# A change to a kernel

A Trainium2 kernel in raw Bass. Each change is traced through the code before it is run; then its result is given, and at the end why.

## The inputs

From the reference program:

~~~python
kernel_name = 'mk_gnn_resnorm_d4_gnn_r16_b71bc1'
~~~

The reference program's inputs, by name, type and shape:

~~~text
x: float32 [6250, 128]
src: int32 [106250]
dst: int32 [106250]
L0_gnn_lin_w: float32 [128, 128]
L0_gnn_lin_b: float32 [128]
L0_gnn_weight: float32 [3, 128, 128]
L0_gnn_w_ih: float32 [384, 128]
L0_gnn_w_hh: float32 [384, 128]
L0_gnn_b_ih: float32 [384]
L0_gnn_b_hh: float32 [384]
L1_gnn_hyperedge_weight: float32 [6250]
L1_gnn_W: float32 [128, 128]
L1_gnn_b: float32 [128]
L1_gnn_gamma: float32 [128]
L1_gnn_beta: float32 [128]
L2_gnn_kernel: float32 [128, 128]
L2_gnn_kernel1: float32 [128, 128]
L2_gnn_kernel2: float32 [128, 128]
L2_gnn_gamma: float32 [128]
L2_gnn_beta: float32 [128]
L3_gnn_We1: float32 [256, 128]
L3_gnn_be1: float32 [128]
L3_gnn_We2: float32 [128, 128]
L3_gnn_be2: float32 [128]
L3_gnn_Wn1: float32 [256, 128]
L3_gnn_bn1: float32 [128]
L3_gnn_Wn2: float32 [128, 128]
L3_gnn_bn2: float32 [128]
~~~

## The kernel

This version passes the check below. Parts that the changes do not touch are left out, as marked.

~~~python
import math
from contextlib import ExitStack
import concourse.bass as bass
from concourse import mybir
F32 = mybir.dt.float32
F32R = mybir.dt.float32r
F16 = mybir.dt.float16
BF16 = mybir.dt.bfloat16
I32 = mybir.dt.int32
I16 = mybir.dt.int16
U8 = mybir.dt.uint8
ALU = mybir.AluOpType
ACT = mybir.ActivationFunctionType
AX_X = mybir.AxisListType.X
P = 128
N = 6250
E = 106250
NB = (N + P - 1) // P
NBP = 52
NP = NBP * P
CB = 2
CN = CB * P
NODE_ITERS = NP // (2 * CN)
NC = 2 * NODE_ITERS
EC = 832
# ... lines 26 to 31 left out
W = 132
# ... lines 33 to 38 left out
ST = 250
# ... lines 40 to 44 left out
EXT = NB * P
EXT_BLOCKS = NBP - NB
assert (E - 1) // RUN <= NP - EXT
GROUPS = 13
GW = NP // GROUPS
KT = 4
TURNS = NBP // KT
TW = KT * GW
# ... lines 53 to 55 left out
RING = 4
SL = 8
SLW = EC // SL
SLE = P * SLW
SHIFTS = 12
TRIES = HALO // SHIFTS
BACK = [min(SLW, HALO - d * SLW) for d in range(-(-HALO // SLW))]
# ... lines 63 to 68 stand in the diff
for reach in (10, 11, 12):
    PIECES.append(-(-(E * GW * reach // N + (0 if reach == 12 else 256)) // P) - KEPT * SLW - sum(PIECES))
# ... lines 71 to 75 left out
FIRST_ORDER = list(range(GROUPS - 2)) + [GROUPS - 1]
FIRST_LAST = GROUPS - 2
EXT_FROM = len(FIRST_ORDER) * TURNS
LAST_FROM = EXT_FROM + len(FIRST_ORDER)
# ... lines 80 to 90 stand in the diff
        self.sem, self.base = sem, base
def wait(eng, sem, value):
    if isinstance(value, int) and value <= 0:
        return
    if isinstance(sem, Count):
        eng.wait_ge(sem.sem, value + sem.base)
    else:
        eng.wait_ge(sem, value)
def turns(eng, count, body, peeled=1):
    for i in range(peeled):
        body(i)
    with eng.Fori(peeled, count) as i:
        body(i)
def gnn(nc, d):
    ctx = ExitStack()
    with ctx:
        def sb(name, shape, dt=F32):
            return ctx.enter_context(nc.sbuf_tensor(name, shape, dt))
        def sem(name):
            return ctx.enter_context(nc.semaphore(name))
        def dram(name, shape, dt=F32):
            return nc.dram_tensor(name, shape, dt, kind="Internal").ap()
# ... lines 113 to 118 left out
        acc = sb("acc", [P, NBP * W])
        stage_r, stage = sb_as("stage", "stage_r", [P, NBP * W])
        tiles_r, big = sb_as("big", "tiles_r", [P, 2 * NP])
# ... lines 122 to 134 left out
        ident = sb("ident", [P, P])
        ident_h = sb("ident_h", [P, P], BF16)
        ident_c = sb("ident_c", [P, P], F16)
        degree = sb("degree", [P, TURNS + 1, NBP])
        ones = sb("ones", [P, P])
        iota = sb("iota", [P, P])
        lower = sb("lower", [P, P])
        sel_blocks = sb("sel_blocks", [P, P])
        step_down = sb("step_down", [P, P])
# ... lines 144 to 150 stand in the diff
        bmv = sb("bmv", [P, 2])
        st6 = sb("st6", [P, 2, CB, 6])
        row0 = sb("row0", [1, P])
        ext_f = sb("ext_f", [P, 40 + 3 * SL])
        ext_i = sb("ext_i", [P, 24 + 2 * SL], I32)
# ... lines 156 to 161 left out
        ps = ctx.enter_context(nc.psum_tensor("ps", [P, 8, 512], F32))
        acc_nm = acc[:, :].rearrange("p (b w) -> p b w", w=W)
        stage_nm = stage[:, :].rearrange("p (b w) -> p b w", w=W)
        stage_rows = stage[:, 0:NP].rearrange("p (b f) -> p b f", f=P)
# ... lines 166 to 172 stand in the diff
        w_e2 = w_late[:, 5 * P:6 * P]
        w_n1 = w_late[:, 6 * P:8 * P]
# ... lines 175 to 189 left out
        tail = NP + 14 * CN
# ... lines 191 to 208 left out
        first = edge_a[7][:, 0:EC]
# ... lines 210 to 235 left out
        zeros_h = rows_flat.bitcast(F16)[:, 0:TW]
        zeros_b = rows_flat.bitcast(BF16)[:, 0:GW]
        tile32 = [big[:, s * TW:(s + 1) * TW] for s in range(3)] + [rows_flat[:, 0:TW]]
        tile_r = [tiles_r[:, s * TW:(s + 1) * TW] for s in range(3)] + [rows_r[:, 0:TW]]
        raw_on = [onehot_flat.bitcast(F16)[:, s * TW:(s + 1) * TW] for s in range(2)]
# ... lines 241 to 254 stand in the diff
        adj_t = dram("adj_t", (CELLS + P * EC, 1), F16)
        adj_s = dram("adj_s", (CELLS, 1), F16)
        ext_node = dram("ext_node", (DX + SL * P, 1), I32)
        table = dram("table", (NP, P))
        degree_row = dram("degree_row", (NP, 1))
        stage_end = sem("stage_end")
# ... lines 261 to 265 left out
        tile_landed = [sem(f"tile_landed{s}") for s in range(RING)]
        rows_opened = sem("rows_opened")
        made = {}
        def S(name):
            if name not in made:
                made[name] = sem(name)
            return made[name]
# ... lines 273 to 297 stand in the diff
            return bass.ds(c * CB, CB)
        LIN_B, B_R, B_Z, B_IN, B_HN, HY_B, HY_G, HY_BE, AT_G, AT_BE, N1_B, SCALE, SHIFT = range(13)
# ... lines 300 to 307 left out
        def tile_blocks(eng, c, which="block"):
# ... lines 309 to 320 left out
        def groups_before(p):
            return GROUPS * p + (len(FIRST_ORDER) if p else 0)
# ... lines 323 to 328 left out
        def matrix(eng, p, body):
            before = turns_before(p)
            body(0, GROUPS - 1, before, 0)
            def groups_of(i):
                for n in range(LOOPED):
                    body(1 + n, LOOPED * i + n, before + TURNS * (1 + n), i)
            turns(eng, (GROUPS - 1) // LOOPED, groups_of)
        STEP = LOOPED * TURNS
        def lower_of(p):
            return lower_rows if p < GRU_LAYERS else lower_late_rows
        def raw_tile(p, s):
            return (raw_att if MODES[p] == "att" else raw_big)[s]
        def matrix_sp(p, sp):
            tiles = (adj_t if p < 4 else adj_s)[0:CELLS, :].rearrange("(r c) a -> r (c a)", c=ROW)
            def body(n, g, first_turn, i):
                for t in range(TURNS):
# ... lines 345 to 354 stand in the diff
        def landed(eng, first_turn, t, i, step=STEP):
            turn = first_turn + t
            eng.wait_ge(tile_landed[turn % RING], 16 * (turn // RING + 1) + 16 * (step // RING) * i)
        ALL, HEAD, REST = (0, KT), (0, 1), (1, KT)
        def first_sp(sp):
            tiles = adj_t[0:CELLS, :].rearrange("(r c) a -> r (c a)", c=ROW)
            def load(turn, g, t, blocks):
                wait(sp, S("cast_act"), turn - RING + 1)
                wait(sp, S("turned"), turn - RING + 1)
                span = slice(blocks[0] * GW, blocks[1] * GW)
                sp.dma_start(raw_tile(0, turn % RING)[:, span], tiles[g * P:(g + 1) * P, t * TW:(t + 1) * TW][:, span]
                             ).then_inc(tile_landed[turn % RING], 16)
            sp.wait_ge(S("need_ready"), 1)
            def group_there(g):
                sp.wait_ge(S("slab_done"), sp.value_load(need[0:1, g:g + 1], min_val=1, max_val=len(UNITS)))
            for n, g in enumerate(FIRST_ORDER):
                group_there(g)
                for t in range(TURNS):
                    load(TURNS * n + t, g, t, ALL if t < TURNS - 1 else HEAD)
            sp.wait_ge(S("at_ext"), 16 * EXT_BLOCKS)
            for n, g in enumerate(FIRST_ORDER):
                load(EXT_FROM + n, g, TURNS - 1, REST)
            group_there(FIRST_LAST)
            for t in range(TURNS):
                load(LAST_FROM + t, FIRST_LAST, t, ALL)
            for s in range(RING):
                sp.wait_ge(turned_stored[s], 16 * -(-(FIRST_TURNS - s) // RING))
        def first_act(act):
            def cast(turn, more, blocks):
                wait(act, S("tile_used"), turn - RING + 1 + more)
# ... lines 385 to 393 left out
            def body(n, g, before, first_turn, i):
# ... lines 395 to 443 left out
                    last.then_inc(S("tile_used"), 1)
# ... lines 445 to 457 left out
                last.then_inc(S("tile_used"), 1)
# ... lines 459 to 466 left out
        def first_dve(dve):
            def turned_out(turn, more, stored_more, g, t, blocks):
# ... lines 469 to 472 left out
                for j in range(KT):
                    last = nc.vector.tensor_scalar(turned[turn % RING][:, j, of, :].rearrange("p m c -> p (m c)"),
                                                   flips[turn % 2][:, j, of, :].rearrange("p m c -> p (m c)"),
                                                   1.0, None, ALU.mult, ALU.add,
                                                   accum_out=degree[:, t, bass.ds(g * KT + j, 1)])
                last.then_inc(S("cast_dve"), 1)
            def group_out(n, g, used):
                dve.wait_ge(S("tile_used"), used)
                nc.vector.tensor_copy(acc[:, bass.ds(g * GW, GW)], psum_fm(0, n)).then_inc(S("group_out"), 1)
            def body(n, g, before, first_turn, i):
# ... lines 483 to 487 left out
                dve.wait_ge(S("tile_used"), turn + 1 + LOOPED * i)
# ... lines 489 to 499 left out
            dve.wait_ge(S("tile_used"), EXT_FROM)
            nc.vector.tensor_copy(ext_cut, psum_fm(0, len(FIRST_ORDER) - 1)[:, P:P + DX]).then_inc(S("ext_cut"), 1)
# ... lines 502 to 505 left out
            g = FIRST_LAST
# ... lines 507 to 512 stand in the diff
                    turn, s = first_turn + t + STEP * i, (first_turn + t) % RING
                    wait(act, S("tile_used"), turn - RING + 1)
                    act.sem_inc(S("act_held"), 1)
                    for m in range(KT):
                        if n == 0 and KT * t + m == NB:
                            act.wait_ge(S("ext_kept"), p + 1)
                        nc.scalar.activation(tile32[s][:, m * GW:(m + 1) * GW], r_rows[:, bass.ds(g * GW, GW)],
                                             ACT.Relu, bias=col(MINUS_ONE),
                                             scale=stage_nm[:, KT * t + m, P + 1:P + 2]).then_inc(S("weight_act"), 1)
            def body(n, g, first_turn, i):
                for t in range(TURNS):
                    turn, s = first_turn + t + STEP * i, (first_turn + t) % RING
# ... lines 525 to 553 stand in the diff
                            pe.wait_ge(S("cast_dve"), turn + 1)
                        if n == 0 and k == NB:
                            last.then_inc(S("ext_done"), 1)
                            if mode == "fm":
# ... lines 558 to 562 left out
                            pe.wait_ge(S("ext_kept"), p + 1)
                        if mode == "fm":
                            tile = tile_r[s][:, m * GW:(m + 1) * GW]
                            cut = P if n == 0 and k >= NB else GW
                            nc.tensor.matmul(psum_fm(p, n)[:, 0:cut], upper_rows[:, k, :], tile[:, 0:cut],
                                             start=k == 0, stop=False, skip_group_check=True)
# ... lines 569 to 579 stand in the diff
        def split_ext(dve, p):
            dve.wait_ge(S("ext_flipped"), p + 1)
            upper(ext_cut, ps[:, 5, 0:DX]).then_inc(S("ext_upper"), 1)
            dve.wait_ge(S("ext_upper"), p + 1)
            rest(lower_of(p)[:, NB:NBP, :].rearrange("p b f -> p (b f)"), ps[:, 5, 0:DX], ext_cut)
# ... lines 585 to 604 stand in the diff
                if mode == "fm":
                    nc.vector.tensor_copy(ext_cut, psum_fm(p, 0)[:, P:P + DX]).then_inc(S("ext_cut"), 1)
# ... lines 607 to 627 stand in the diff
                            dve.wait_ge(S("weight_act"), KT * (turn - turns_before(p)) + m + 1)
                            last = nc.vector.scalar_tensor_tensor(part, part, 1.0, raw_tile(p, s)[:, m * GW:(m + 1) * GW],
                                                                  ALU.add, ALU.mult)
                            if n == 0 and KT * t + m == NB - 1:
# ... lines 632 to 641 stand in the diff
                        if n == 0 and t == TURNS - 1:
                            keep_ext()
# ... lines 644 to 648 left out
        def edge_pool(pool):
            idx_ready, summed = S("idx_ready"), S("summed")
            def body(i):
# ... lines 652 to 664 left out
        def edge_act(act):
# ... lines 666 to 668 left out
            def body(i):
# ... lines 670 to 740 left out
        def tslot(s):
            return ps[:, 4 + s, 0:CN]
        def flip_pe(tag, pe, src, c, s, ready):
            taken, done = F("flip_taken", tag), F("flip_done", tag)
            wait(pe, ready, c + 1)
            wait(pe, taken, c - 1)
            for b in range(CB):
                last = nc.tensor.transpose(ps[:, 4 + s, b * P:(b + 1) * P], src[:, b * P:(b + 1) * P], ident[:, :])
            last.then_inc(done.sem, 1)
# ... lines 750 to 763 left out
        def chain(dve):
            if not chained:
                chained.append(Steps(dve, "dve_chain", 0))
            return chained[0]
        def hold(eng):
            eng.sem_inc(S("held"), 1)
# ... lines 770 to 808 left out
        def norm_act(n, act):
# ... lines 810 to 812 left out
            def body(i):
                for s in range(CB):
                    b = i * 2 * CB + CB + s
                    blk = x_nm[:, bass.ds(b, 1), :].rearrange("p b f -> p (b f)")
                    nc.scalar.activation(blk, blk, ACT.Identity, bias=small[:, 3, bass.ds(b, 1)],
                                         scale=small[:, 1, bass.ds(b, 1)]).then_inc(S("act_normed"), 1)
            turns(act, NODE_ITERS, body)
        def safe_inverse_dve(dve, of):
            one = chain(dve)
            one(nc.vector.tensor_copy(small[:, 0, :], of))
            one(nc.vector.tensor_scalar(small[:, 2, :], small[:, 0, :], 0.0, None, ALU.is_gt))
            one(nc.vector.tensor_tensor(small[:, 1, :], small[:, 0, :], small[:, 2, :], ALU.mult))
            one(nc.vector.tensor_scalar(small[:, 3, :], small[:, 2, :], -1.0, 1.0, ALU.mult, ALU.add))
            one(nc.vector.tensor_tensor(small[:, 1, :], small[:, 1, :], small[:, 3, :], ALU.add))
            one(nc.vector.reciprocal(small[:, 1, :], small[:, 1, :]))
            one(nc.vector.tensor_tensor(small[:, 1, :], small[:, 1, :], small[:, 2, :], ALU.mult))
        def batch_dve(n_done, dve, src, gamma, beta, scale, shift):
            one = chain(dve)
# ... lines 831 to 840 left out
        def batch_act(n_done, act, scale):
            act.wait_ge(S("batch_var"), n_done + 1)
            nc.scalar.activation(scale, bmv[:, 1:2], ACT.Sqrt).then_inc(S("batch_std"), 1)
        def vec(ap):
            return ap.rearrange("(p a) -> p a", a=1)
        def tmp(j, s):
            return big[:, NP + (2 * j + s) * CN:NP + (2 * j + s + 1) * CN]
        def tmp_acc(j, s):
            return acc[:, (2 * j + s) * CN:(2 * j + s + 1) * CN]
        def zero_cells(act, out, g, name):
            nc.scalar.dma_start(out[g * P * ROW:(g + 1) * P * ROW, :].rearrange("(p k c) a -> p k (c a)", p=P, k=TURNS),
                                zeros_h.unsqueeze(1).to_broadcast([P, TURNS, TW])).then_inc(S(name), 16)
        block = ctx.enter_context(nc.Block())
# ... lines 854 to 883 stand in the diff
                full = (SL - 1) * SLE
                rows_full = (E - full) // SLW
# ... lines 886 to 891 left out
                sp.dma_start(slabs(view)[rows_full:rows_full + 1, SL - 1, 0:E - full - rows_full * SLW],
                             d[name][full + rows_full * SLW:E].rearrange("(p c) -> p c", p=1)).then_inc(S(landed_on), 16)
# ... lines 894 to 904 left out
            sp.wait_ge(S("padded"), 3)
            x_in(sp)
            for j, ap in ((LIN_B, d["L0_gnn_lin_b"]), (13, d["L0_gnn_b_ih"][0:P]), (14, d["L0_gnn_b_ih"][P:2 * P]),
                          (B_IN, d["L0_gnn_b_ih"][2 * P:3 * P]), (15, d["L0_gnn_b_hh"][0:P]),
                          (16, d["L0_gnn_b_hh"][P:2 * P]), (B_HN, d["L0_gnn_b_hh"][2 * P:3 * P]),
                          (HY_B, d["L1_gnn_b"]), (HY_G, d["L1_gnn_gamma"]), (HY_BE, d["L1_gnn_beta"]),
# ... lines 911 to 924 stand in the diff
            for k, e in enumerate((begins[1], begins[2], begins[3] - 1)):
# ... lines 926 to 938 left out
            sp.wait_ge(S("ext_stored"), 16 * SL)
            sp.dma_start(ext_i[:, 0:EXT_BLOCKS], ext_node[0:DX, :].rearrange("(k p) a -> p (k a)", p=P),
                         allow_slow_non_contiguous=True).then_inc(S("ext_moved"), 16)
# ... lines 942 to 951 stand in the diff
                            (w_att[:, 2 * P:3 * P], d["L2_gnn_kernel2"]),
# ... lines 953 to 962 left out
            sp.dma_start(degree_row.rearrange("(b p) a -> p (b a)", p=P), small[:, 4, :],
                         allow_slow_non_contiguous=True).then_inc(S("sp_moved"), 16)
# ... lines 965 to 990 left out
            full = NB - 1
# ... lines 992 to 1001 left out
        def _(pool):
# ... lines 1003 to 1085 left out
            for n in range(len(UNITS)):
# ... lines 1087 to 1090 left out
                if n < 2:
                    zeroed(GROUPS + n)
                if n == 2:
# ... lines 1094 to 1100 stand in the diff
                    pool.wait_ge(S("pairs_ready"), 1)
                    for g in range(TG):
                        nc.gpsimd.indirect_dma_start(pair_rows[:, g, :], None, edges.rearrange("(t e) a -> t (e a)", e=P),
# ... lines 1104 to 1108 left out
                    scatter_cells(adj_t, cell_at, f"at_written{n % 2}", unit_from(n) + c)
                if n == len(UNITS) - 2:
# ... lines 1111 to 1116 stand in the diff
            act.wait_ge(S("edges_in"), 64)
            zeroing = []
            act.wait_ge(S("consts"), 1)
            for groups_zeroed in ZEROED:
# ... lines 1121 to 1124 left out
                act.sem_inc(S("zeroed"), 1)
# ... lines 1126 to 1167 left out
                    nc.scalar.copy(x_fm[:, cslice(c)], tmp(6, s)).then_inc(Q("h_kept", p).sem, 1)
# ... lines 1169 to 1171 left out
                                   ).then_inc(Q("gru_copied", p).sem, 1)
# ... lines 1173 to 1195 left out
            for i in range(NODE_ITERS):
                wait(act, Q("gru_upper", 2), i + 1)
                nc.scalar.copy(upper_rows[:, i * 2 * CB:(i + 1) * 2 * CB, :].rearrange("p b f -> p (b f)"),
                               big[:, NP + i % 2 * 4 * P:NP + (i % 2 + 1) * 4 * P]).then_inc(Q("gru_copied", 2).sem, 1)
# ... lines 1200 to 1202 left out
            act.wait_ge(S("inverse_done"), 1)
            def hyper_scale(i):
# ... lines 1205 to 1220 stand in the diff
            def product_out(c, s):
# ... lines 1222 to 1237 stand in the diff
                for s in range(2):
                    c = 2 * i + s
                    wait(act, F("flip_done", "_hr"), c - 1)
                    nc.scalar.activation(tmp(0, s), big[:, cslice(c)], ACT.Relu,
                                         bias=col(SHIFT), scale=col(SCALE)).then_inc(S("hy_relu"), 1)
# ... lines 1243 to 1246 left out
            def copy_fm(tag):
                def body(i):
# ... lines 1249 to 1256 left out
            def exponentials(c, s):
# ... lines 1258 to 1263 left out
                for b in range(CB):
                    blk = bass.ds(c * CB + b, 1)
                    last = nc.scalar.activation(stage_nm[:, blk, 0:P].rearrange("p b f -> p (b f)"),
                                                ps[:, 4 + s, b * P:(b + 1) * P], ACT.Copy,
                                                scale=stage_nm[:, blk, P:P + 1].rearrange("p b f -> p (b f)"))
# ... lines 1269 to 1331 left out
        def _(pe):
# ... lines 1333 to 1514 left out
            for c in range(NC):
# ... lines 1516 to 1519 left out
                last.then_inc(S("flip_done"), 1)
# ... lines 1521 to 1523 left out
            def product(c, s):
                wait(pe, F("flip_taken", "_hy"), c + 1)
                wait(pe, S("hy_out"), c - 1)
                nc.tensor.matmul(ps[:, s, 0:CN], w_hyper[:, :], tmp(1, s), start=True, stop=True)\
                    .then_inc(S("hy_product"), 1)
# ... lines 1529 to 1535 stand in the diff
            product(NC - 1, 1)
# ... lines 1537 to 1629 left out
        def _(dve):
# ... lines 1631 to 1637 stand in the diff
            nc.vector.memset(cols[:, MINUS_ONE:MINUS_ONE + 1], -1.0)
# ... lines 1639 to 1641 left out
            def steps_up(step, asked):
                step(nc.vector.tensor_copy(last_dst, slabs(dst_s)[:, :, SLW - 1]))
                dve.sem_inc(asked, 1)
# ... lines 1645 to 1667 left out
            with dve.If(dve.value_load(flag[0:1, 0:1], min_val=0, max_val=E)):
# ... lines 1669 to 1671 left out
                for r in range(2):
# ... lines 1673 to 1677 left out
                    with dve.Fori(0, MASKB) as b:
                        counts = Steps(dve, "sort_counts", 1, MASKB * r)
                        counts.chunk(b)
                        counts(nc.vector.tensor_scalar(mask, bins, iota[:, bass.ds(b, 1)], None, ALU.is_equal, ALU.add,
                                                       accum_out=count_b[:, bass.ds(b, 1)]))
# ... lines 1683 to 1901 left out
            dve.wait_ge(S("pairs_ready"), 2)
# ... lines 1903 to 1909 stand in the diff
            step(nc.vector.tensor_scalar(ext_val[:, :], node_f, 0.0, None, ALU.is_gt))
# ... lines 1911 to 1916 left out
            dve.sem_inc(S("cells_ready"), 1)
# ... lines 1918 to 1934 left out
            for p in range(GRU_LAYERS):
# ... lines 1936 to 1944 left out
                    nc.vector.tensor_tensor(blk, blk, tslot(s), ALU.add).then_inc(S("flip_taken"), 1)
# ... lines 1946 to 1949 left out
                    upper(tmp(7, s), tslot(s)).then_inc(Q("gru_upper", p).sem, 1)
# ... lines 1951 to 1961 left out
                    nc.vector.tensor_tensor(tmp(6, s), tmp(5, s), tmp(3, s), ALU.add).then_inc(Q("h_ready", p).sem, 1)
# ... lines 1963 to 1977 left out
                if last_layer:
                    nc.vector.memset(x_nm[:, NB - 1:NBP, :], 0.0).then_inc(S("padded"), 1)
# ... lines 1980 to 1985 left out
                else:
                    keep_rows(NC - 2, 0)
# ... lines 1988 to 1994 stand in the diff
            one(nc.vector.tensor_copy(ext_f[:, 8:11], ext_i[:, 8:11]))
            one(nc.vector.tensor_copy(ext_f[:, 12:15], ext_i[:, 12:15]))
            for k in range(EXT_BLOCKS):
# ... lines 1998 to 2000 left out
            dve.sem_inc(S("sums_asked"), 1)
# ... lines 2002 to 2004 left out
            def split_late(i):
# ... lines 2006 to 2009 left out
                wait(dve, Q("gru_copied", 2), i - 1)
                hold(dve)
                x_of = x_nm[:, rows_of, :].rearrange("p b f -> p (b f)")
                upper(cut, x_of).then_inc(Q("gru_upper", 2).sem, 1)
                wait(dve, Q("gru_upper", 2), i + 1)
# ... lines 2015 to 2018 left out
            matrix_dve(3, dve)
# ... lines 2020 to 2042 stand in the diff
            def hyper_residual(i):
                for s in range(2):
                    c = 2 * i + s
                    blk = x_nm[:, bslice(c), :].rearrange("p b f -> p (b f)")
                    wait(dve, F("flip_done", "_hr"), c + 1)
                    nc.vector.tensor_tensor(blk, blk, tslot(s), ALU.add).then_inc(S("flip_taken"), 1)
# ... lines 2049 to 2084 left out
            one = chain(dve)
# ... lines 2086 to 2150 left out
~~~

## The check

Each version is built for the chip and then run in the instruction-level simulator with its race detector on. The run must end, and the outputs must be finite and agree with the reference within bounds. A version can fail by a data race, a semaphore race, a deadlock, NaN or inf, wrong values, a read of memory that it has not written, or a refusal by the build. The simulator fills memory that was never written with NaN and refuses most reads of bytes that still belong to an earlier tile.

## Change 1, to the kernel above

~~~diff
--- before.py
+++ after.py
@@ -63,6 +63,7 @@
 assert HALO % SHIFTS == 0 and TRIES % 4 == 0 and RUN > SLW and SL * SLE == P * EC
 ZEROED = [(GROUPS - 1, 0, 1), (2, 3, 4, 5), (6, 7, 8, 9, 10, 11)]
 PASS_TURNS = GROUPS * TURNS
+AW = P + 2
 RELAID = 2
 KEPT = SL - RELAID
 PIECES = []
@@ -80,11 +81,8 @@
 FIRST_TURNS = LAST_FROM + TURNS
 LOOPED = 4
 EDGE_PASS = 6
-VECTORS = 16
+VECTORS = 14
 LOW = 12
-PARTS = 3
-PW = P + 1
-PROW = PARTS * PW + 1
 DX = EXT_BLOCKS * P
 class Count:
     def __init__(self, sem, base):
@@ -144,7 +142,7 @@
         tile_iota = sb("tile_iota", [P, TP], F16)
         cols = sb("cols", [P, 24])
         small = sb("small", [P, 6, NBP])
-        hyper_w = sb("hyper_w", [P, NBP])
+        ext_w = sb("ext_w", [P, EXT_BLOCKS])
         mv = sb("mv", [P, NBP, 2])
         mv_chunk = sb("mv_chunk", [P, 2, CB, 2])
         bst = sb("bst", [P, NST, 6])
@@ -166,7 +164,6 @@
         upper_rows = stage_r[:, 0:NP].rearrange("p (b f) -> p b f", f=P)
         lower_rows = lower_r[:, :].rearrange("p (b f) -> p b f", f=P)
         lower_late_rows = lower_late[:, :].rearrange("p (b f) -> p b f", f=P)
-        parts = big[:, 0:NBP * PROW // 2].bitcast(BF16).rearrange("p (b w) -> p b w", w=PROW)
         w_comb = w_late[:, 0:9 * P].rearrange("p (l m) -> p l m", l=3)
         w_att = w_late[:, 0:3 * P]
         w_e1 = w_late[:, 3 * P:5 * P]
@@ -241,14 +238,17 @@
         raw_big = raw_on + [big[:, tail + s * TW // 2:tail + (s + 1) * TW // 2].bitcast(F16) for s in range(2)]
         raw_att = raw_on + [x_fm[:, s * TW // 2:(s + 1) * TW // 2].bitcast(F16) for s in range(2)]
         assert 3 * TW <= NP and 2 * CH * W >= TW and tail + TW <= 2 * NP
-        assert NBP * PROW // 2 <= tail
         ext_cut = big[:, NP:NP + DX]
         flips = [ps[:, 2 * q:2 * q + 2, :].rearrange("p b f -> p (b f)").bitcast(F16)
                  .rearrange("p (j m c) -> p j m c", j=KT, m=KT) for q in range(2)]
         turned = [big[:, at:at + TW // 2].bitcast(F16).rearrange("p (j m c) -> p j m c", j=KT, m=KT)
                   for at in [tail - (3 - s) * TW // 2 for s in range(3)] + [tail + TW]]
         assert tail - 3 * TW // 2 >= NP + DX and tail + 3 * TW // 2 <= 2 * NP and len(turned) == RING
+        weight_sums = degree[:, :, :].rearrange("p t k -> p (t k)")[:, 0:GROUPS * NBP]
+        weights_of = [big[:, tail - 3 * TW // 2 + k * GW:tail - 3 * TW // 2 + (k + 1) * GW] for k in range(2)]
+        weighed_out = big[:, tail - 3 * TW // 2 + 2 * GW:tail - 3 * TW // 2 + 3 * GW]
         edges = dram("edges", (P * EC, 1), I32)
+        hyper_row = dram("hyper_row", (NP, 1))
         relay_at = dram("relay_at", (RELAID * SLE, 1), I32)
         relay_val = dram("relay_val", (RELAID * SLE, 1), F16)
         edges_half = dram("edges_half", (P * EC, 1), I32)
@@ -273,25 +273,24 @@
         row_landed = [Count(S(f"at_written{h}"), 16 * sum(UNITS[h::2])) for h in range(2)] + \
             [Count(S(f"row_landed{s}"), 0) for s in range(2, 2 * CH)]
         turned_stored = [S(f"turned_stored{s}") for s in range(RING)]
+        weights_landed = [Count(S(f"turned_stored{s}"), 16 * -(-(FIRST_TURNS - s) // RING)) for s in range(2)]
+        def weights_before(p, s):
+            return (p - 1) * ((GROUPS + 1 - s) // 2)
         TURNED = ["_h0x", 0, 1, 2, "_hp", "_hy", "_hr", "_x2", "_x3"]
         CUT = ["_h0x", "_x2", "_x3"]
         def F(name, tag):
             return Count(S(name), NC * (CUT if name == "cut" else TURNED).index(tag))
         moves = {"rz_ready": NC, "nh_ready": NC, "r_ready": NC, "z_ready": NC, "n_ready": NC, "n_in": NC,
-                 "h_ready": NC, "h_kept": NC, "gru_upper": NC, "gru_copied": NC,
-                 "split_upper": NODE_ITERS, "split_rest": NODE_ITERS, "split_middle": NODE_ITERS}
+                 "h_ready": NC, "h_kept": NC, "gru_upper": NC, "gru_copied": NC}
         def Q(name, p):
             return Count(S(name), moves[name] * p)
-        MODES = ["fm", "fm", "fm", "fm", "parts", "att"]
-        WIDTHS = [P, P, P, P, PW, P + 2]
-        UNCAST = [0, 0, 0, 0, 0, PASS_TURNS]
+        MODES = ["fm", "fm", "fm", "fm", "fm", "att"]
+        WEIGHED = {1: ((0, 3), (0,)), 2: ((1,), (1, 3)), 3: ((2,), (2,))}
         def upper(out, value):
             return nc.vector.tensor_scalar(out.bitcast(I32), value.bitcast(I32), LOW, LOW, ALU.logical_shift_right,
                                            ALU.logical_shift_left)
         def rest(out, value, cut):
             return nc.vector.tensor_tensor(out, value, cut, ALU.subtract)
-        def part(r):
-            return parts[:, :, r * PW:(r + 1) * PW]
         def cslice(c):
             return bass.ds(c * CN, CN)
         def bslice(c):
@@ -345,10 +344,12 @@
                     turn, s = first_turn + t + STEP * i, (first_turn + t) % RING
                     if MODES[p] == "fm":
                         wait(sp, S("cast_act"), turn - RING + 1)
-                    if MODES[p] == "parts":
-                        wait(sp, S("tile_used"), turn - RING + 1)
-                    else:
-                        wait(sp, S("cast_dve"), turn - RING + 1 - UNCAST[p])
+                    wait(sp, S("cast_dve"), turn - RING + 1)
+                    if t == 0 and p in WEIGHED:
+                        if not (n < 2 and isinstance(i, int)):
+                            wait(sp, S("cast_dve"), first_turn - TURNS + STEP * i)
+                        sp.dma_start(weights_of[n % 2], hyper_row[bass.ds(g * GW, GW), :].rearrange("c a -> a c")
+                                     .to_broadcast([P, GW])).then_inc(weights_landed[n % 2].sem, 16)
                     sp.dma_start(raw_tile(p, s), tiles[bass.ds(g * P, P), t * TW:(t + 1) * TW]
                                  ).then_inc(tile_landed[s], 16)
             matrix(sp, p, body)
@@ -507,6 +508,7 @@
             for t in range(TURNS):
                 turned_out(LAST_FROM + t, 0, 0, g, t, ALL)
             group_out(2 * len(FIRST_ORDER), g, FIRST_TURNS)
+            chain(dve)(nc.vector.tensor_reduce(small[:, 4, :], degree[:, 0:TURNS, :].rearrange("p t k -> p k t"), AX_X, ALU.add))
         def matrix_act(p, act):
             def weighed(n, g, first_turn, i):
                 for t in range(TURNS):
@@ -525,29 +527,24 @@
                     landed(act, first_turn, t, i)
                     wait(act, S("tile_used"), turn - RING + 1)
                     nc.scalar.copy(tile_r[s][:, 0:TW // 2], raw_tile(p, s)[:, 0:TW // 2]).then_inc(S("cast_act"), 1)
-            if MODES[p] != "parts":
-                matrix(act, p, weighed if MODES[p] == "att" else body)
-        def psum_nm(p, n, m, w):
-            return ps[:, 4 * ((groups_before(p) + n) % 2) + m, 0:w]
+            matrix(act, p, weighed if MODES[p] == "att" else body)
+        def psum_nm(p, n, m):
+            return ps[:, 4 * ((groups_before(p) + n) % 2) + m, 0:AW]
         def psum_fm(p, n):
             return ps[:, 6 + (groups_before(p) + n) % 2, :]
         def matrix_pe(p, pe):
-            w, mode = WIDTHS[p], MODES[p]
+            mode = MODES[p]
             def body(n, g, first_turn, i):
                 wait(pe, S("group_out"), groups_before(p) + n - 1 + LOOPED * i)
                 for t in range(TURNS):
                     turn, s = first_turn + t + STEP * i, (first_turn + t) % RING
-                    if mode == "parts":
-                        landed(pe, first_turn, t, i)
                     for m in range(KT):
                         k = KT * t + m
                         if mode == "att":
                             if n == 0 and k == NB - 1:
                                 pe.wait_ge(S("weighed_first"), 1)
                             elif m == 0 or n == 0 and k == NB:
-                                pe.wait_ge(S("cast_dve"), turn + 1 - UNCAST[p])
-                        elif mode == "parts":
-                            pass
+                                pe.wait_ge(S("cast_dve"), turn + 1)
                         elif m == 0:
                             pe.wait_ge(S("cast_act"), turn + 1)
                         elif m == KT // 2:
@@ -569,11 +566,9 @@
                             last = nc.tensor.matmul(psum_fm(p, n)[:, 0:cut], lower_of(p)[:, k, :], tile[:, 0:cut],
                                                     start=False, stop=k == NBP - 1, skip_group_check=True)
                             continue
-                        tile, moving, width = (raw_tile(p, s), parts, PARTS * PW) if mode == "parts" else \
-                            (tile32[s], stage_nm, w)
-                        tile = tile[:, m * GW:(m + 1) * GW]
+                        tile = tile32[s][:, m * GW:(m + 1) * GW]
                         for j in range(1 if n == 0 and k >= NB else KT):
-                            last = nc.tensor.matmul(psum_nm(p, n, j, width), tile[:, j * P:(j + 1) * P], moving[:, k, 0:width],
+                            last = nc.tensor.matmul(psum_nm(p, n, j), tile[:, j * P:(j + 1) * P], stage_nm[:, k, 0:AW],
                                                     start=k == 0, stop=k == NBP - 1, skip_group_check=True)
                     last.then_inc(S("tile_used"), 1)
             matrix(pe, p, body)
@@ -585,20 +580,14 @@
             nc.vector.tensor_copy(upper_rows[:, NB:NBP, :].rearrange("p b f -> p (b f)"), ext_cut
                                   ).then_inc(S("ext_kept"), 1)
         def matrix_dve(p, dve):
-            w, mode = WIDTHS[p], MODES[p]
-            def summed_parts(q, count):
-                return ps[:, q:q + count, 0:PARTS * PW].rearrange("p b (r w) -> p b w r", r=PARTS)
+            mode = MODES[p]
             def group_out(n, g, used):
                 dve.wait_ge(S("tile_used"), used)
                 if mode == "fm":
                     nc.vector.tensor_copy(acc[:, bass.ds(g * GW, GW)], psum_fm(p, n)).then_inc(S("group_out"), 1)
                     return
                 q = 4 * ((groups_before(p) + n) % 2)
-                if mode == "parts":
-                    nc.vector.tensor_reduce(acc_nm[:, bass.ds(g * KT, KT), 0:w], summed_parts(q, KT), AX_X, ALU.add
-                                            ).then_inc(S("group_out"), 1)
-                    return
-                nc.vector.tensor_copy(acc_nm[:, bass.ds(g * KT, KT), 0:w], ps[:, q:q + KT, 0:w]
+                nc.vector.tensor_copy(acc_nm[:, bass.ds(g * KT, KT), 0:AW], ps[:, q:q + KT, 0:AW]
                                       ).then_inc(S("group_out"), 1)
             def keep_ext():
                 dve.wait_ge(S("ext_done"), p)
@@ -607,21 +596,20 @@
                     split_ext(dve, p)
                     return
                 q = 4 * (groups_before(p) % 2)
-                if mode == "parts":
-                    one = chain(dve)
-                    value = stage_nm[:, NB:NBP, 0:PW]
-                    one(nc.vector.tensor_reduce(value, summed_parts(q + 1, EXT_BLOCKS), AX_X, ALU.add))
-                    one(nc.vector.tensor_copy(part(0)[:, NB:NBP, :], value))
-                    one(rest(value, value, part(0)[:, NB:NBP, :]))
-                    one(nc.vector.tensor_copy(part(1)[:, NB:NBP, :], value))
-                    rest(part(2)[:, NB:NBP, :], value, part(1)[:, NB:NBP, :]).then_inc(S("ext_kept"), 1)
-                    return
-                nc.vector.tensor_copy(stage_nm[:, NB:NBP, 0:w], ps[:, q + 1:q + KT, 0:w]).then_inc(S("ext_kept"), 1)
+                nc.vector.tensor_copy(stage_nm[:, NB:NBP, 0:AW], ps[:, q + 1:q + KT, 0:AW]).then_inc(S("ext_kept"), 1)
+            def weighed(n, g, first_turn, t, i):
+                if t == 0:
+                    wait(dve, weights_landed[n % 2], 16 * weights_before(p, n % 2) + 16 * (n // 2 + 1) + 16 * (LOOPED // 2) * i)
+                    hold(dve)
+                for m in WEIGHED[p][t % 2]:
+                    if KT * t + m < NB:
+                        nc.vector.scalar_tensor_tensor(weighed_out, raw_tile(p, (first_turn + t) % RING)[:, m * GW:(m + 1) * GW],
+                                                       1.0, weights_of[n % 2], ALU.mult, ALU.mult,
+                                                       accum_out=weight_sums[:, bass.ds(g * NBP + KT * t + m, 1)])
             def body(n, g, first_turn, i):
                 for t in range(TURNS):
                     turn, s = first_turn + t + STEP * i, (first_turn + t) % RING
-                    if mode != "parts":
-                        landed(dve, first_turn, t, i)
+                    landed(dve, first_turn, t, i)
                     if mode == "att":
                         for m in range(KT):
                             part = tile32[s][:, m * GW:(m + 1) * GW]
@@ -632,10 +620,9 @@
                                 last.then_inc(S("weighed_first"), 1)
                                 keep_ext()
                         last.then_inc(S("cast_dve"), 1)
-                    elif mode == "parts":
-                        if n == 0 and t == TURNS - 1:
-                            keep_ext()
                     else:
+                        if p in WEIGHED:
+                            weighed(n, g, first_turn, t, i)
                         wait(dve, S("tile_used"), turn - RING + 1)
                         nc.vector.tensor_copy(tile_r[s][:, TW // 2:TW], raw_tile(p, s)[:, TW // 2:TW]
                                               ).then_inc(S("cast_dve"), 1)
@@ -854,30 +841,6 @@
         def x_in(sp):
             sp.dma_start(x_nm[:, 0:NB - 1, :], d["x"][0:(NB - 1) * P, :].rearrange("(b p) f -> p b f", p=P)).then_inc(S("x_in"), 16)
             sp.dma_start(x_nm[0:N - (NB - 1) * P, NB - 1, :], d["x"][(NB - 1) * P:N, :]).then_inc(S("x_in"), 16)
-        def four(t, i, w):
-            return t[:, bass.ds(i * 2 * CB, 2 * CB), 0:w]
-        def split_act(p, act, source, w, ready):
-            def first(i):
-                ready(i)
-                act.sem_inc(S("act_held"), 1)
-                nc.scalar.copy(four(part(0), i, w), four(source, i, w)).then_inc(S("split_upper"), 1)
-            def second(i):
-                wait(act, Q("split_rest", p - 4), i + 1)
-                act.sem_inc(S("act_held"), 1)
-                nc.scalar.copy(four(part(1), i, w), four(stage_nm, i, w)).then_inc(S("split_middle"), 1)
-            turns(act, NODE_ITERS, first)
-            turns(act, NODE_ITERS, second)
-        def split_dve(p, dve, source, w):
-            def first(i):
-                wait(dve, Q("split_upper", p - 4), i + 1)
-                hold(dve)
-                rest(four(stage_nm, i, w), four(source, i, w), four(part(0), i, w)).then_inc(S("split_rest"), 1)
-            def second(i):
-                wait(dve, Q("split_middle", p - 4), i + 1)
-                hold(dve)
-                rest(four(part(2), i, w), four(stage_nm, i, w), four(part(1), i, w))
-            turns(dve, NODE_ITERS, first)
-            turns(dve, NODE_ITERS, second)
         @block.sync
         def _(sp):
             def edges_load(view, name, landed_on):
@@ -911,14 +874,12 @@
                           (AT_G, d["L2_gnn_gamma"]), (AT_BE, d["L2_gnn_beta"]), (N1_B, d["L3_gnn_bn1"])):
                 sp.dma_start(col(j), vec(ap)).then_inc(S("vectors_in"), 16)
             sp.dma_start(col(E2_B), vec(d["L3_gnn_be2"])).then_inc(S("vectors_in"), 16)
-            full = NB - 1
-            sp.wait_ge(S("padded"), 4)
-            sp.dma_start(hyper_w[:, 0:full], d["L1_gnn_hyperedge_weight"][0:full * P].rearrange("(b p) -> p b", p=P),
-                         allow_slow_non_contiguous=True).then_inc(S("vectors_in"), 16)
-            sp.dma_start(hyper_w[0:N - full * P, full:NB], vec(d["L1_gnn_hyperedge_weight"][full * P:N]))\
-                .then_inc(S("vectors_in"), 16)
+            sp.dma_start(hyper_row[0:N, :].rearrange("(p c) a -> p (c a)", p=ST // 5), d["L1_gnn_hyperedge_weight"]
+                         .rearrange("(p c) -> p c", p=ST // 5)).then_inc(S("ext_moved"), 16)
             sp.wait_ge(S("consts"), 2)
             sp.dma_start(ext_node.rearrange("(p c) a -> p (c a)", p=P), zeros_h[:, 0:2 * (DX // P + SL)].bitcast(I32))\
+                .then_inc(S("ext_moved"), 16)
+            sp.dma_start(hyper_row[N:EXT, :].rearrange("(p c) a -> p (c a)", p=1), zeros_h[0:1, 0:2 * (EXT - N)].bitcast(F32))\
                 .then_inc(S("ext_moved"), 16)
             sp.wait_ge(S("cells_ready"), 1)
             begins = [KEPT * SLE + P * sum(PIECES[0:k]) for k in range(len(PIECES))]
@@ -942,10 +903,17 @@
             sp.wait_ge(S("vectors_in"), 16 * VECTORS)
             end_stage(sp, nc.sync)
             for p in range(GRU_LAYERS):
-                matrix_sp(p, sp) if p else first_sp(sp)
+                if p == 0:
+                    first_sp(sp)
+                    sp.wait_ge(S("ext_stored"), 16 * (SL + EXT_BLOCKS))
+                    sp.dma_start(hyper_row[EXT:NP, :].rearrange("(k p) a -> p (k a)", p=P), ext_w[:, :],
+                                 allow_slow_non_contiguous=True).then_inc(S("ext_moved"), 16)
+                    sp.wait_ge(S("ext_moved"), 16 * 5)
+                else:
+                    matrix_sp(p, sp)
                 end_stage(sp, nc.sync)
                 if p == GRU_LAYERS - 1:
-                    sp.wait_ge(S("padded"), 5)
+                    sp.wait_ge(S("padded"), 4)
                     x_in(sp)
                 end_stage(sp, nc.sync)
             for ap, src in ((w_att[:, 0:P], d["L2_gnn_kernel"]), (w_att[:, P:2 * P], d["L2_gnn_kernel1"]),
@@ -1094,7 +1062,7 @@
                     pool.wait_ge(S("zeroed"), len(ZEROED))
                 if n == SL // 2:
                     pool.wait_ge(S("cells_ready"), SL + 1)
-                    pool.wait_ge(S("ext_moved"), 16)
+                    pool.wait_ge(S("ext_moved"), 48)
                     for t in range(SL):
                         nc.gpsimd.indirect_dma_start(ext_node, bass.IndirectOffsetOnAxis(ext_i[:, 24 + t:25 + t], 0),
                                                      ext_i[:, 24 + SL + t:25 + SL + t], None).then_inc(S("ext_stored"), 16)
@@ -1111,6 +1079,9 @@
                     pool.wait_ge(S("cells_ready"), SL + 2)
                     scatter_ext(adj_t, 16, "at_ext")
             unit_written(len(UNITS) - 1)
+            for k in range(EXT_BLOCKS):
+                nc.gpsimd.indirect_dma_start(ext_w[:, k:k + 1], None, hyper_row[0:N, :],
+                                             bass.IndirectOffsetOnAxis(ext_i[:, k:k + 1], 0)).then_inc(S("ext_stored"), 16)
             edge_pool(pool)
         @block.scalar
         def _(act):
@@ -1205,16 +1176,19 @@
                 for s in range(2):
                     c = 2 * i + s
                     wait(act, F("flip_done", "_hp"), c + 1)
-                    for n in range(CB):
-                        b = c * CB + n
-                        last = nc.scalar.activation(stage_nm[:, bass.ds(b, 1), 0:P].rearrange("p b f -> p (b f)"),
-                                                    ps[:, 4 + s, n * P:(n + 1) * P],
-                                                    ACT.Copy, scale=small[:, 1, bass.ds(b, 1)])
+                    wait(act, S("split_rest"), c - 1)
+                    for b in range(CB):
+                        last = nc.scalar.activation(tmp(0, s)[:, b * P:(b + 1) * P], ps[:, 4 + s, b * P:(b + 1) * P],
+                                                    ACT.Copy, scale=small[:, 1, bass.ds(c * CB + b, 1)])
                     last.then_inc(S("flip_taken"), 1)
+                    if not (isinstance(c, int) and c == 0):
+                        hyper_upper(c - 1, 1 - s)
+            def hyper_upper(c, s):
+                act.wait_ge(S("split_rest"), c + 1)
+                nc.scalar.copy(upper_rows[:, bslice(c), :].rearrange("p b f -> p (b f)"), tmp(1, s)
+                               ).then_inc(S("split_upper"), 1)
             turns(act, NODE_ITERS, hyper_scale)
-            def scaled_ready(i):
-                wait(act, F("flip_taken", "_hp"), (i + 1) * 2)
-            split_act(4, act, stage_nm, PW, scaled_ready)
+            hyper_upper(NC - 1, 1)
             end_stage(act, nc.scalar)
             matrix_act(4, act)
             end_stage(act, nc.scalar)
@@ -1222,16 +1196,13 @@
                 act.wait_ge(S("hy_product"), c + 1)
                 nc.scalar.activation(big[:, cslice(c)], ps[:, s, 0:CN], ACT.Identity, bias=col(HY_B))\
                     .then_inc(S("hy_out"), 1)
+            for c in range(2):
+                product_out(c, c)
             def hyper_product(i):
                 for s in range(2):
-                    c = 2 * i + s
-                    wait(act, F("flip_done", "_hy"), c + 1)
-                    wait(act, S("hy_product"), c - 1)
-                    nc.scalar.copy(tmp(1, s), tslot(s)).then_inc(S("flip_taken"), 1)
-                    if not (isinstance(c, int) and c == 0):
-                        product_out(c - 1, 1 - s)
-            turns(act, NODE_ITERS, hyper_product)
-            product_out(NC - 1, 1)
+                    product_out(2 * i + s, s)
+            with act.Fori(1, NODE_ITERS) as i:
+                hyper_product(i)
             batch_act(0, act, col(SCALE))
             end_stage(act, nc.scalar)
             def hyper_relu(i):
@@ -1529,7 +1500,10 @@
             def hyper_product(i):
                 for s in range(2):
                     c = 2 * i + s
-                    flip_pe("_hy", pe, tmp(0, s), c, s, S("hy_scaled"))
+                    wait(pe, S("hy_scaled"), c + 1)
+                    wait(pe, F("flip_taken", "_hy"), c - 1)
+                    nc.tensor.matmul(ps[:, 4 + s, 0:CN], ones[:, :], tmp(0, s), start=True, stop=True
+                                     ).then_inc(S("flip_done"), 1)
                     if not (isinstance(c, int) and c == 0):
                         product(c - 1, 1 - s)
             turns(pe, NODE_ITERS, hyper_product)
@@ -1631,7 +1605,6 @@
             for view in (dst_s, src_s):
                 nc.vector.memset(view[:, slab(SL - 1)], PAD_NODE).then_inc(S("padded"), 1)
             nc.vector.memset(x_nm[:, NB - 1:NBP, :], 0.0).then_inc(S("padded"), 1)
-            nc.vector.memset(hyper_w[:, :], 0.0).then_inc(S("padded"), 1)
             step = chain(dve)
             nc.vector.memset(ones_row, 1.0)
             nc.vector.memset(small[:, :, :], 0.0)
@@ -1903,7 +1876,7 @@
             dve.wait_ge(S("vectors_in"), 16 * VECTORS)
             nc.vector.tensor_tensor(col(B_R), col(13), col(15), ALU.add)
             step(nc.vector.tensor_tensor(col(B_Z), col(14), col(16), ALU.add))
-            dve.wait_ge(S("ext_moved"), 32)
+            dve.wait_ge(S("ext_moved"), 64)
             node_f, node, node_a, node_b = ext_f[:, 16:19], ext_i[:, 0:3], ext_f[:, 20:23], ext_f[:, 24:27]
             node_ai, node_bi = ext_f[:, 28:31].bitcast(I32), ext_f[:, 32:35].bitcast(I32)
             step(nc.vector.tensor_copy(node_f, node))
@@ -1988,7 +1961,6 @@
                     keep_rows(NC - 1, 1)
                 end_stage(dve, nc.vector)
             one = chain(dve)
-            one(nc.vector.tensor_reduce(small[:, 4, :], degree[:, 0:TURNS, :].rearrange("p t k -> p k t"), AX_X, ALU.add))
             node = ext_i[:, 0:EXT_BLOCKS]
             one(nc.vector.tensor_scalar(ext_i[:, 8:11], node, P - 1, None, ALU.bitwise_and))
             one(nc.vector.tensor_scalar(ext_i[:, 12:15], node, 7, None, ALU.logical_shift_right))
@@ -2020,23 +1992,42 @@
             end_stage(dve, nc.vector)
             dve.sem_inc(S("degree_ready"), 1)
             safe_inverse_dve(dve, small[:, 4, :])
-            chain(dve)(nc.vector.tensor_copy(stage_nm[:, :, P], hyper_w[:, :]))
             dve.sem_inc(S("inverse_done"), 1)
-            split_dve(4, dve, stage_nm, PW)
+            def hyper_split(i):
+                for s in range(2):
+                    c = 2 * i + s
+                    wait(dve, F("flip_taken", "_hp"), c + 1)
+                    wait(dve, S("split_upper"), c - 1)
+                    hold(dve)
+                    upper(tmp(1, s), tmp(0, s)).then_inc(S("split_cut"), 1)
+                    wait(dve, S("split_cut"), c + 1)
+                    rest(lower_late_rows[:, bslice(c), :].rearrange("p b f -> p (b f)"), tmp(0, s), tmp(1, s)
+                         ).then_inc(S("split_rest"), 1)
+            turns(dve, NODE_ITERS, hyper_split)
             end_stage(dve, nc.vector)
             matrix_dve(4, dve)
             end_stage(dve, nc.vector)
-            safe_inverse_dve(dve, acc_nm[:, :, P])
+            one = chain(dve)
+            one(nc.vector.memset(small[:, 5, :], 0.0))
+            one(nc.vector.tensor_reduce(small[:, 5, 0:NB], weight_sums.rearrange("p (g b) -> p b g", b=NBP)[:, 0:NB, :],
+                                        AX_X, ALU.add))
+            safe_inverse_dve(dve, small[:, 5, :])
+            def node_scaled(c, s):
+                wait(dve, F("flip_done", "_hy"), c + 1)
+                wait(dve, S("hy_product"), c - 1)
+                nc.vector.tensor_tensor(tmp(1, s), acc[:, cslice(c)], ps[:, 4 + s, 0:CN], ALU.mult).then_inc(S("flip_taken"), 1)
             def node_scale(i):
                 for s in range(2):
                     c = 2 * i + s
                     wait(dve, F("flip_done", "_hy"), c - 1)
                     for b in range(CB):
-                        last = nc.vector.tensor_scalar(tmp(0, s)[:, b * P:(b + 1) * P],
-                                                       acc_nm[:, bass.ds(c * CB + b, 1), 0:P].rearrange("p b f -> p (b f)"),
+                        last = nc.vector.tensor_scalar(tmp(0, s)[:, b * P:(b + 1) * P], ident[:, :],
                                                        small[:, 1, bass.ds(c * CB + b, 1)], None, ALU.mult)
                     last.then_inc(S("hy_scaled"), 1)
+                    if not (isinstance(c, int) and c == 0):
+                        node_scaled(c - 1, 1 - s)
             turns(dve, NODE_ITERS, node_scale)
+            node_scaled(NC - 1, 1)
             dve.wait_ge(S("hy_out"), 2 * NODE_ITERS)
             batch_dve(0, dve, big, col(HY_G), col(HY_BE), col(SCALE), col(SHIFT))
             end_stage(dve, nc.vector)
~~~

### Trace

1. Hunks, in order.
- Constants: `AW`; `VECTORS` 16 to 14; the parts constants go.
- Buffers: `hyper_w` goes and `ext_w` comes. `parts` goes. `weight_sums` overlays `degree`; `weights_of` and `weighed_out` lie in `big`; `hyper_row` is DRAM.
- Counters: `weights_landed` sits on `turned_stored`. `MODES[4]` becomes "fm". `WEIGHED` is new and `UNCAST` goes.
- Matrix code: SP loads weights, DVE weighs in passes 1 to 3, and the parts branches go. The degree reduction moves to the end of `first_dve`.
- SP and Pool: new `hyper_row` loads, `ext_w` gathers, `ext_moved` and `padded` counts.
- Hyper stage: ACT scales into `tmp(0, s)`, DVE splits, and the inverse node weight is broadcast by a `ones` matmul.

2. Vector and padding counts. The loop has 13 columns and `E2_B` makes 14. `padded` gets dst, src and x memsets, which is 3, and the last-layer memset, which is 4. `sp.wait_ge(S("padded"), 4)` agrees.

3. `ext_moved`. The printed increments are `hyper_row[0:N]` (16), zeroed `ext_node` (32), zeroed `hyper_row[N:EXT]` (48), the `ext_i` load (64) and the `ext_w` store (80). Pool's wait at 48 cannot be met by the fourth, because SP issues that after `ext_stored` 16*SL, which Pool raises after its wait. DVE's 64 cannot be met by the fifth, which waits for the gathers. `16 * 5` is the total.

4. The gathers read `ext_i[:, k:k + 1]`, which SP loads. Pool has waited for `cells_ready` at SL + 2, and DVE raises that after its `ext_moved` wait of 64. This also orders the `hyper_row[0:N]` load. The rows 0..6249, 6250..6271 and 6272..6655 are each written once, and SP waits for 80 before ending the stage, so pass 1 reads written bytes. The 50 by 125 rearrangement fits 6250.

5. Space inside `big`. NP is 6656, `tail` 10240, TW 2048. `weights_of` starts at 10240 - 3072 = 7168 and `weighed_out` ends at 8704. `ext_cut` ends at 7040, casts end at 6144, raw tiles start at 10240. `turned[0]` and `turned[1]` held these bytes in pass 0, and SP waits for every `turned_stored` before the stage ends.

6. Weight loads. Is a slot overwritten early? For n = 2, SP waits `first_turn - TURNS`, which is before + 13: group 0 is cast. The cast follows `weighed` on the DVE queue, a strict FIFO, so its completion covers the read. For i = 1, n = 1 the index is a register, so the wait applies: before + 13 - 13 + 52, groups 0 to 3 finished, and the slot's last user was group 3.

7. Landing counts. Slot 0 has n = 0, 2, 4, then 2 and 4 on two more trips: 7 per pass. Slot 1 has 6. `(GROUPS + 1 - s) // 2` gives 7 and 6. On trip 1, n = 2 waits for 2 + 2 = 4 loads; n = 0, 2, 4 took three. The base is 46 and 45 pieces for 181 first turns, which SP has drained.

8. Coverage. Even t: m 0 and 3, then 1, then 2. Odd t: 0, then 1 and 3, then 2. All four m are met once. At t = 12 only k = 48 is below NB and pass 1 takes it. The sum reads only `0:NB`, and `small[:, 5, :]` is zeroed first, so nothing unwritten enters. The accumulator index tops out at 675, below the row `degree[:, TURNS, :]`. Partition is source and column is target, so this is the weight sum the old pass 4 formed in its extra column; ext columns carry the represented node's weight.

9. Does `scalar_tensor_tensor` with `accum_out` add? The passing `tensor_scalar` names its reduction through `ALU.add`; here both operators are `mult` and both are used by the elementwise form. The Trainium skill does not say how this instruction picks its reduction, so this remains a risk of wrong values.

10. `weighed_out` is written by two consecutive DVE instructions at even turns of pass 1, with no wait between. Nothing reads it. The engine is a strict FIFO and the streams are the same addresses in the same order. This is a write after write of dead data; a strict detector could name it.

11. The moved reduction reads `degree`. The last four writers are `turned_out(LAST_FROM + 12, ...)`, which increment `cast_dve`. Then `group_out` waits `tile_used` and copies PSUM, and the reduction follows. The Trainium skill's Vector page says the drain does not make a same-engine read after write safe, while one intervening DVE op removed the measured staleness. The copy is such an op. No printed line waits on `cast_dve`; whether PE waits for it before the last `tile_used` is in left-out lines. This stays open as a possible race.

12. Does row 4 of `small` survive the GRU layers? The printed users take rows 0 to 3; the other lines are left out.

13. Pass 4 as "fm". `cast_act`, `cast_dve`, `ext_cut`, `ext_flipped`, `ext_upper` now count on through pass 4, and `split_ext` waits for p + 1 = 5. Pass 5 waits `cast_dve` at turn + 1 without `UNCAST`, matching pass 4's new increments. `lower_of(4)` is `lower_late_rows`, which `hyper_split` refills.

14. Hyper split by hand. c = 0: ACT writes `tmp(0, 0)`, DVE cuts into `tmp(1, 0)`, waits `split_cut` 1, writes the rest, `split_rest` 1. c = 1: ACT scales, then `hyper_upper(0, 0)` waits `split_rest` 1 and raises `split_upper`. c = 2: ACT waits `split_rest` 1, DVE waits `split_upper` 1 before reusing `tmp(1, 0)`. The last copy is `hyper_upper(NC - 1, 1)`. No cycle.

15. Broadcast. `tmp(0, s)` holds diagonal blocks; `ones` transposed times it gives each node's scale on every partition. DVE multiplies `acc` by it, with one PSUM input. PE waits `flip_taken` c - 1 before bank 4 + s, DVE waits `hy_product` c - 1 before `tmp(1, s)`, ACT takes c = 0 and 1 before its loop. Last: `node_scaled(51, 1)`, `product(51, 1)`, and ACT at i = 25 takes 50 and 51. Counts agree.

16. Weighing. Counters, layouts and aliases close. The riskiest new access is the reduction over `degree` in step 11, with only the intervening copy in `group_out` between; the next are the unwaited `weighed_out` rewrite and the accumulator's reduction. None is shown to fail by printed lines. The forecast is a pass, with a data race as the likeliest failure.

Verdict before the run: it passes the check (chance of passing: 63 in 100).

### Result

The version failed with a data race.

~~~text
RaceCondition: Single-core race (core 0)
READ(degree) without proper synchronization with prior op WRITE(degree) which is DVE instruction #1379, but this READ is only synchronized with DVE instructions through #1378.
Prior Instruction I-32175 : DVE TensorScalarPtr out=[dt.float16@big_set+24576:[[26624, 128], [1, 512]], dt.float32@degree_set+616:[[728, 128], [1, 1]]] in=[dt.float16@ps_set+2048:[[8192, 128], [1, 512]], 1] op0=AluOpType.mult reverse0=False op1=AluOpType.add reverse1=False apply_transpose=False is_tensor_scalar_addr=False is_scalar_tensor_tensor=False is_tensor_tensor_scan=False negate_second_output=False 
Current Instruction I-32188 : DVE TensorReduce out=[dt.float32@small_set+208:[[312, 128], [1, 52]]] in=[dt.float32@degree_set:[[728, 128], [1, 52], [52, 13]]] op=AluOpType.add axis=AxisListType.X  update:S[dve_chain]++1
~~~

## Trying a fix

Step 11 found this fault: the `TensorReduce` reads `degree`, whose write #1379 (turn 179, t = 11, column 44) is unordered, since the read is covered only through #1378. The copy in between supplies no wait. The moved reduction needs `cast_dve` at `FIRST_TURNS`.

~~~diff
--- before.py
+++ after.py
@@ -509,4 +509,5 @@
                 turned_out(LAST_FROM + t, 0, 0, g, t, ALL)
             group_out(2 * len(FIRST_ORDER), g, FIRST_TURNS)
+            dve.wait_ge(S("cast_dve"), FIRST_TURNS)
             chain(dve)(nc.vector.tensor_reduce(small[:, 4, :], degree[:, 0:TURNS, :].rearrange("p t k -> p k t"), AX_X, ALU.add))
         def matrix_act(p, act):
~~~

Each call of `turned_out` raises `cast_dve` once on its last write, so `FIRST_TURNS` marks turn 180 and covers every earlier DVE write of `degree`. All these increments precede the wait on the same queue, so no deadlock should follow, and pass 1 raises it only afterwards. The open risks lie behind this fault: the unwaited rewrites of `weighed_out`, the reduction that `scalar_tensor_tensor` applies for `accum_out`, and left-out users of row 4 of `small`. Chance of passing: 66 in 100.

The patched version failed with a data race.

~~~text
RaceCondition: Single-core race (core 0)
WRITE(big) without proper synchronization with prior op WRITE(big) which is DVE instruction #1571, but this WRITE is only synchronized with DVE instructions through #1570.
Prior Instruction I-32363 : DVE TensorScalarPtr out=[dt.float32@big_set+8192:[[13312, 128], [1, 512]], dt.float32@degree_set+624:[[728, 128], [1, 1]]] in=[dt.float16@onehot_set+2048:[[4096, 128], [1, 512]], 1, dt.float32@big_set+7168:[[13312, 128], [1, 512]]] op0=AluOpType.mult reverse0=False op1=AluOpType.mult reverse1=False apply_transpose=False is_tensor_scalar_addr=False is_scalar_tensor_tensor=True is_tensor_tensor_scan=False negate_second_output=False 
[cut]
~~~

### A second try, on top of the first

The `degree` fault of the first try is gone, and one that it hid now shows, the one named in step 10. The message is cut before its current instruction. #1571 writes `weighed_out` at `big` + 8192 and the sum at `degree` + 624, which is group 12, t = 0, m = 0; a later DVE write of the same bytes is covered only through #1570. By the code that is m = 3 of the same turn. Every weighing reuses `weighed_out`, across turns too, and none raises a semaphore. A repair must make each weighing wait for all earlier ones. `WEIGHED` selects 19, 18 and 12 blocks per group in passes 1 to 3, so 637 increments in all. `split_cut`, used by DVE alone afterwards, can carry them with a base of `GROUPS * NB`.

~~~diff
--- before.py
+++ after.py
@@ -287,4 +287,6 @@
         MODES = ["fm", "fm", "fm", "fm", "fm", "att"]
         WEIGHED = {1: ((0, 3), (0,)), 2: ((1,), (1, 3)), 3: ((2,), (2,))}
+        def blocks_of(p):
+            return [KT * t + m for t in range(TURNS) for m in WEIGHED[p][t % 2] if KT * t + m < NB]
         def upper(out, value):
             return nc.vector.tensor_scalar(out.bitcast(I32), value.bitcast(I32), LOW, LOW, ALU.logical_shift_right,
@@ -605,7 +607,11 @@
                 for m in WEIGHED[p][t % 2]:
                     if KT * t + m < NB:
+                        blocks = blocks_of(p)
+                        wait(dve, S("split_cut"), GROUPS * sum(len(blocks_of(q)) for q in range(1, p)) + len(blocks) * n
+                             + blocks.index(KT * t + m) + LOOPED * len(blocks) * i)
                         nc.vector.scalar_tensor_tensor(weighed_out, raw_tile(p, (first_turn + t) % RING)[:, m * GW:(m + 1) * GW],
                                                        1.0, weights_of[n % 2], ALU.mult, ALU.mult,
-                                                       accum_out=weight_sums[:, bass.ds(g * NBP + KT * t + m, 1)])
+                                                       accum_out=weight_sums[:, bass.ds(g * NBP + KT * t + m, 1)]
+                                                       ).then_inc(S("split_cut"), 1)
             def body(n, g, first_turn, i):
                 for t in range(TURNS):
@@ -2002,5 +2008,5 @@
                     hold(dve)
                     upper(tmp(1, s), tmp(0, s)).then_inc(S("split_cut"), 1)
-                    wait(dve, S("split_cut"), c + 1)
+                    wait(dve, Count(S("split_cut"), GROUPS * NB), c + 1)
                     rest(lower_late_rows[:, bslice(c), :].rearrange("p b f -> p (b f)"), tmp(0, s), tmp(1, s)
                          ).then_inc(S("split_rest"), 1)
~~~

Each weighing now waits for exactly the number issued before it: n and i count groups as the weight loads do, and the block's index counts within the group. The three passes sum to 49 blocks over 13 groups, the base that the hyper split adds. All increments and waits are on DVE, so neither a cycle nor a semaphore race should arise. The remaining risks are the reduction applied for `accum_out` and left-out users of `small` row 4. Chance of passing: 66 in 100.

The patched version passed the check.

The run confirms both orders together, and its values agree with both `ALU.mult` operators kept. It was not run on a chip. The patch cures both races. The second cause says "A repair must make each weighing wait for all earlier ones". That is too strong: separate outputs, reused only after a wait that covers the old writer, would also do at `weighed_out`.

## Why change 1 failed

The rule, from the messages and the Vector page: on DVE a same-engine read after write needs a semaphore wait or an explicit drain between the two. `group_out` waits only for `tile_used`, and no printed line made the moved reduction wait for the last `cast_dve`. In the passing kernel the reduction stood after all GRU layers, with `end_stage` calls between; those likely ordered it.

The second rule comes from the second message: the check also asks for order between two DVE writes of the same bytes, even when nothing reads them. The kernel before the change had no `weighed_out`.

On a chip, the Vector page measured that one intervening DVE op removes the staleness of a read, and `group_out`'s copy intervenes. Harm from the first race is thus unlikely, but the page offers that as a measurement, not a guarantee. For the second, nothing reads `weighed_out`, so its content cannot reach an output. Not run on a chip.

The trace in hindsight. Step 11 found the pair, set the measurement about an intervening op beside it, saw that "No printed line waits on `cast_dve`" (true only of the printed lines of pass 0) and left the race open. That measurement concerns stale values on a chip; the check asks for a semaphore. Step 16 then ranked the access as riskiest yet forecast a pass. Step 11 also named only turn 180's four writers; turn 179's are unordered too.

Step 10 called the double write of `weighed_out` dead data and said that "a strict detector could name it". The second run did. Step 10 named only the even turns of pass 1, but `WEIGHED[2]` makes the same pair at the odd turns of pass 2, and weighings of successive turns share the buffer as well.

Step 8's top accumulator index is 12 × 52 + 48 = 672, not 675, since k stays below 49; its conclusion stands. Step 15's last indices are wrong too: `NODE_ITERS` is 6656 // 512 = 13 and `NC` is 26, so the last calls are `node_scaled(25, 1)` and `product(25, 1)`, and ACT takes 24 and 25 at i = 12; the counts still agree. Step 12's sentence that the printed users of `small` take rows 0 to 3 is too wide: the printed `degree_row` transfer and the call of `safe_inverse_dve` on `small[:, 4, :]` read row 4, though neither writes it. The doubts of step 9 about the accumulator and of step 12 about row 4 of `small` did not stop the patched version, which leaves both as they were.

To carry over. When a reduction moves up behind the DVE instructions that accumulate its input, look for a wait on their own completion semaphore at its full count; an intervening DVE op does not order the pair for the race detector, and a wait on another engine's counter orders it only as far as that engine's waits, directly or through other engines, cover the writer. Ask the same of a DVE output that nothing reads: the detector also wants its rewrites ordered.
